# A change to a kernel

A Trainium2 kernel in raw Bass. Each change is traced through the code before it is run; then its result is given, and at the end why.

## The inputs

From the reference program:

~~~python
kernel_name = 'mk_conv_preact_d2_conv_nchw192_r2_4ca40f'
~~~

The reference program's inputs, by name, type and shape:

~~~text
x: float32 [4, 96, 128, 128]
L0_conv_ln_w: float32 [96]
L0_conv_ln_b: float32 [96]
L0_conv_q_w: float32 [96, 96]
L0_conv_q_dw: float32 [96, 1, 3, 3]
L0_conv_kv_w: float32 [48, 96]
L0_conv_kv_dw: float32 [48, 1, 3, 3]
L0_conv_proj_w: float32 [96, 96]
L0_conv_temperature: float32 [8, 1, 1]
L1_conv_w1: float32 [96, 96, 1, 1]
L1_conv_w3: float32 [96, 96, 3, 3]
L1_conv_w5: float32 [96, 96, 5, 5]
L1_conv_wd: float32 [96, 96, 3, 3]
L1_conv_wf: float32 [96, 384, 1, 1]
~~~

## The kernel

This version passes the check below. Parts that the changes do not touch are left out, as marked.

~~~python
from contextlib import ExitStack
import concourse.bass as bass
from concourse import mybir
def build_program(nc, x, ln_w, ln_b, q_w, q_dw, kv_w, kv_dw, proj_w, temperature, w1, w3, w5, wd, wf, out):
    f32, f16, bf16, i32 = mybir.dt.float32, mybir.dt.float16, mybir.dt.bfloat16, mybir.dt.int32
    ALU = mybir.AluOpType
    ACT = mybir.ActivationFunctionType
    AX = mybir.AxisListType
    B, C, H, W = x.shape
    P = 128
    HEADS, GROUPS = 8, 32
    CG = C // GROUPS
    KV = kv_w.shape[0]
    KC = KV // 2
    HD = C // HEADS
    CO = C + KV
    QK = C + KC
    EPS = 1e-5
    BANK = 512
    AR = BANK // W
    AT = H // AR
    AD = 4
    NP = CO + C
    DC = 6
    DK = CO // DC
    DM = 3 * DC
    BW = 129
    GR = 8
    GS = H // GR
    VP = 32
    LR = 8
    LS = H // LR
    XL = LR * W // BANK
    UG = 4
    TAPS = 25
    YSCALE = 32.0
    WTOP = 2048.0
    OR = 3
    BPU = 4
    UR = OR * BPU
    UNITS = -(-H // UR)
    LASTB = -(-(H - (UNITS - 1) * UR) // OR)
    LASTR = H - (UNITS - 1) * UR
    HC = W // 2
    PC = HC + 2
    RW = 2 * PC
    NPT = 5
    PLAIN = NPT * RW
    BLK = PLAIN + NPT * PC
    PART = 2 * (RW + PC)
    PARTS = ((0, 2 * RW, PART), (PART, PART + 3 * RW, BLK))
    plain_at = lambda p: (p - 3) * RW if p > 2 else PART + p * RW
    sum_at = lambda p: 2 * RW + (p - 3) * PC if p > 2 else PART + 3 * RW + p * PC
    YR = UR + 2
    SLOTS = 2 * (BPU + 1)
    KIND_TAPS = (2, 3, 3)
    KIND_AT = (0, 2, 5)
    PLANE_AT = (None, 0, PC)
    POINTS = (4, 3, 1, 0, 2)
    SECOND = {0: 5, 1: 6, 3: 7, 4: 8}
    NRT = 9
    NLOW = NPT + 2 * NRT
    BANKS = ((0, 2, 4, 6, 0), (2, 4, 0, 6, 2))
    KCOL = 256
    unit_blocks = lambda u: LASTB if u == UNITS - 1 else BPU
    ctx = ExitStack()
    with ctx:
        def sb(name, shape, dt=f32):
            return ctx.enter_context(nc.sbuf_tensor(name, shape, dt))
        START = 4
        counted = []
        def sem(name):
            counted.append(ctx.enter_context(nc.semaphore(name)))
            return counted[-1]
        def plain_sem(name):
            return ctx.enter_context(nc.semaphore(name))
        X = sb("X", [C, H * W])
        WORK = CO * H
        region = sb("region", [P, 26478])
        Q = region[:, 0:WORK].rearrange("p (c h) -> p c h", c=CO)
# ... lines 81 to 87 left out
        FOLDED_AT = (2 * 8 * NRT + NLOW) * C // 2 - 5 * 5 * C
        folded = W32[:, FOLDED_AT:].rearrange("p (y n) -> p y n", y=5)
        proj = sb("proj", [C, NP])
        V = sb("V", [P, 3, 3 * CO])
# ... lines 92 to 101 left out
        ps = ctx.enter_context(nc.psum_tensor("ps", [P, 8, BANK], f32))
# ... lines 103 to 111 left out
        T = work[:, 1940:1940 + 2 * DM * BW].rearrange("p (i m x) -> p i m x", i=2, m=DM)
        vT = work[:, 1940:1940 + AT * P]
        S = work[:, 0:2 * GR * QK].rearrange("p (i r c) -> p i r c", i=2, r=GR)
        vs = work[:, 6040:6040 + 2 * GR * VP].rearrange("p (i r c) -> p i r c", i=2, r=GR)
        Qf = region[:, 0:WORK]
        RING = SLOTS * BLK
        ring = lambda k: region[:, k * RING // 2:(k + 1) * RING // 2].bitcast(f16).rearrange("p (s e) -> p s e", e=BLK)
        hi, hi2, lo = (ring(k) for k in range(3))
        LOW_AT = 3 * RING // 2
        CSUM_AT = LOW_AT + BPU * BLK // 2
        PLN_AT = CSUM_AT + BPU * NPT * PC
        Y2_AT = PLN_AT + BPU * PLAIN
        ACC_AT = Y2_AT + YR * RW
        OB_AT = ACC_AT + 3 * UR * HC
# ... lines 126 to 128 left out
        acc = f32at(ACC_AT, 3 * UR * HC).rearrange("p (i c n) -> p i c n", i=OR, c=3)
        LOWF_AT, PLNF_AT, Y2F_AT = LOW_AT, Y2_AT - 5 * PLAIN, ACC_AT
        YF = 5 * OR + 2
        assert LOWF_AT + 5 * BLK // 2 <= PLNF_AT and Y2F_AT + YF * RW <= OB_AT + UR * W
        def buffers(u):
            nb = 5 if u == 0 else unit_blocks(u)
            low_at, pln_at, y2_at, cs_at = (LOWF_AT, PLNF_AT, Y2F_AT, Y2F_AT) if u == 0 else (LOW_AT, PLN_AT, Y2_AT, CSUM_AT)
            low = region[0:C, low_at:low_at + nb * BLK // 2].bitcast(f16).rearrange("p (k e) -> p k e", e=BLK)
            pln = f32at(pln_at, nb * PLAIN).rearrange("p (k e) -> p k e", e=PLAIN)
            y2 = f32at(y2_at, (OR * nb + 2) * RW).rearrange("p (r e) -> p r e", e=RW)
            if u == 0:
                cs = [f32at(at, 5 * n * PC).rearrange("p (k e) -> p k e", k=5) for at, n in ((Y2F_AT + YF * RW, 2), (Y2F_AT, 3))]
            else:
                whole = f32at(cs_at, nb * NPT * PC).rearrange("p (k e) -> p k e", k=nb)
                cs = [whole[:, :, 3 * PC:], whole[:, :, 0:3 * PC], whole]
            return nb, low, pln, y2, cs
        def new_slots(u, i):
            return (0, 5) if u == 0 else (5 * i + 1, 5 * i + 1 + unit_blocks(u))
# ... lines 147 to 165 left out
        def col(i, n=C):
            return small[0:n, i:i + 1]
        LNW, LNB, TEMP, MEAN, VAR, MG, DEV, VG, RSTD, SA, SBI, AMAX, POW, WSC, OSC, DIAG, RN, NMX, DEN, RDEN, RES0 = range(21)
        GMAX, FMAX = 25, 26
        SUM, SQ, SHIFT, SPARE, MEAN2, NSH = 31, 32, 33, 34, 35, 36
        OSC_MHALF, OSC_MSIXTH, OSC_SIXTH, OSC_THIRD, OSC_THIRDS, OSC_HALF = range(37, 43)
        OSCS = ((OSC, 1.0), (OSC_MHALF, -0.5), (OSC_MSIXTH, -1.0 / 6), (OSC_SIXTH, 1.0 / 6), (OSC_THIRD, 1.0 / 3),
                (OSC_THIRDS, 2.0 / 3), (OSC_HALF, 0.5))
        def pair(name):
            return [sem(name + "0"), sem(name + "1")]
# ... lines 176 to 215 left out
        s_zero = sem("zero_rows")
        s_pl = sem("row_planes")
        s_eta = sem("neighbour_differences")
        s_h = sem("high_parts")
        s_l = sem("low_parts")
        s_ext = pair("parts_placed")
        s_extlo = pair("low_parts_placed")
        s_dup = pair("shared_block_copied")
        s_firstp = pair("first_unit_placed")
        s_firstlo = pair("first_unit_low_parts_placed")
        EXT, EXTLO, DUP, FIRSTP, FIRSTLO = 2 * 16, 8 * 16, 6 * 16, 2 * 16, 5 * 16
        NPLACES = 14
        s_cv = sem("convolved_point")
        s_t1 = sem("first_point_copied")
        s_acc = sem("output_steps")
        s_res = sem("residual_added")
        s_out = sem("output_written")
        NPL, NH, NL, NCV, NACC = 8, 8, 4, 5, 9
        s_wt = plain_sem("weights_placed")
        NLOADS = 13
        N_RES, N_AMAX, N_GMAX, N_WSC = 7, 8, 10, 14
        N_COPIES = 4
        N_TURNED = 3 * (3 + 2)
        N_SPLIT = 12 + NRT * 6 + 1
        NPOOL = 17
        N_MEAN, N_VG, N_AFF = 1, 4, 7
        N_PRE, N_PPRE = 7, 2
        N_DIAG, N_SCALED, N_NMX, N_ATT, N_MBLK = 4, 6, 9, 11, 12
        SETS = AT // 4
        N_MEAN2 = N_MBLK + 3
        N_VG2, N_AFF2 = N_MEAN2 + 6, N_MEAN2 + 9
        N_MEANN = N_AFF2 + 3
        N_VGN, N_AFFN = N_MEANN + 6, N_MEANN + 9
        NST, NPST = N_AFFN, 6
        block = ctx.enter_context(nc.Block())
        class Steps:
            def __init__(self, s, base=0):
                self.s, self.base, self.n = s, base, 0
            def done(self, ins):
                ins.then_inc(self.s, 1)
                self.n += 1
            def value(self):
                return self.base + self.n
        @block.sync
        def _(sync):
            loads = [
                (qw, q_w), (kvw, kv_w), (pw, proj_w),
# ... lines 263 to 277 left out
            for dst, src in loads:
                sync.dma_start(dst, src).then_inc(s_w, 16)
            assert len(loads) == NLOADS
            for m in range(LS):
                sync.dma_start(X[:, m * LR * W:(m + 1) * LR * W],
                               x[0:1, :, m * LR:(m + 1) * LR, :].rearrange("o c h w -> (o c) (h w)")).then_inc(s_first[m // UG], 16)
            def stage_rows(b, c, j, free):
                sync.wait_ge(s_ns, b * AT + free + START)
                sync.dma_start(stage[j], x[bass.ds((b + 1) % B, 1), :, c * AR:(c + 1) * AR, :]
                               .rearrange("o c h w -> (o c) (h w)")).then_inc(s_nl[j], 16)
            def place_weights():
                sync.wait_ge(s_split, N_SPLIT)
                places = [(wh[C:P], wh[0:32]), (wl[C:P], wh[32:64])]
                for q in range(2):
                    places.append((wp[32 * q:32 * q + 32, 0:NPT, :], wh[64:C, 0:NPT, q, :]))
                    places.append((wp[64 + 32 * q:96 + 32 * q, 0:2, :], wh[64:C, NPT:NPT + 2, q, :]))
                    places.append((wp[64 + 32 * q:96 + 32 * q, 3:5, :], wh[64:C, NPT + 2:NPT + 4, q, :]))
                for ck in (1, 2):
                    at = NPT + NRT * (ck - 1)
                    for q in range(3):
                        places.append((wp[32 * q:32 * q + 32, at:at + NRT, :], wh[64:C, :, KIND_AT[ck] + q, :]))
                for dst, src in places:
                    sync.dma_start(dst, src).then_inc(s_wt, 16)
                assert len(places) == NPLACES
            def place_groups(signal, dst, low, at, m, k, part):
                x, z, end = PARTS[part]
                last = z - x
                sync.dma_start(dst[64:96, :, x:z - 2], low[64:96, :, x + 2:z]).then_inc(signal, 16)
                sync.dma_start(lo[64:96, at:at + m, z:end], low[64:96, k:k + m, z:end]).then_inc(signal, 16)
                sync.dma_start(lo[96:P, at:at + m, z:end - 1], low[64:96, k:k + m, z + 1:end]).then_inc(signal, 16)
            def place_first(b, part):
                low = buffers(0)[1]
                x, end = PARTS[part][0], PARTS[part][2]
                signal = s_firstp[part]
                sync.wait_ge(s_l, b * UNITS * NL + 2 * part + 2 + START)
                sync.dma_start(hi[C:P, 0:5, x:end], low[0:32, :, x:end]).then_inc(signal, 16)
                sync.dma_start(hi2[C:P, 0:5, x:end], low[32:64, :, x:end]).then_inc(signal, 16)
                sync.dma_start(lo[0:32, 0:5, x:end], low[64:96, :, x:end]).then_inc(s_firstlo[part], 16)
                sync.dma_start(lo[32:64, 0:5, x:end - 1], low[64:96, :, x + 1:end]).then_inc(s_firstlo[part], 16)
                place_groups(s_firstlo[part], lo[:, 0:5], low, 0, BPU, 1, part)
            def place_low(b, u):
                i = u % 2
                nb, low = buffers(u)[0:2]
                a, e = new_slots(u, i)
                flat = lambda t: t.rearrange("p s e -> p (s e)")
                sync.wait_ge(s_l, (b * UNITS + u + 1) * NL + START)
                sync.dma_start(flat(hi[C:P, a:e]), flat(low[0:32])).then_inc(s_ext[i], 16)
                sync.dma_start(flat(hi2[C:P, a:e]), flat(low[32:64])).then_inc(s_ext[i], 16)
                sync.dma_start(flat(lo[0:32, a:e]), flat(low[64:96])).then_inc(s_extlo[i], 16)
                sync.dma_start(flat(lo[32:64, a:e])[:, 0:nb * BLK - 1], flat(low[64:96])[:, 1:nb * BLK]).then_inc(s_extlo[i], 16)
                for part in range(2):
                    place_groups(s_extlo[i], lo[:, a:e], low, 5 * i, nb, 0, part)
            def write_out(b, u):
                r = LASTR if u == UNITS - 1 else UR
                rows = slice(u * UR, u * UR + r)
                sync.wait_ge(s_res, b * UNITS + u + 1 + START)
                sync.dma_start(out[bass.ds(b, 1), :, rows, :].rearrange("o c h w -> (o c) (h w)"), ob[:, 0:r * W]).then_inc(s_out, 16)
                with sync.If(b < B - 1):
                    sync.dma_start(X[:, u * UR * W:(u * UR + r) * W],
                                   x[bass.ds((b + 1) % B, 1), :, rows, :].rearrange("o c h w -> (o c) (h w)")) \
                        .then_inc(s_xlast if u == UNITS - 1 else s_x, 16)
            with sync.Fori(0, B) as b:
                sync.wait_ge(s_q, (b + 1) * AT + START)
                for c in range(AT):
                    stage_rows(b, c, c % 3, c - 2)
                with sync.If(b < 1):
                    place_weights()
                place_first(b, 0)
                place_first(b, 1)
                place_low(b, 1)
                for u in range(UNITS):
                    if u + 2 < UNITS:
                        place_low(b, u + 2)
                    write_out(b, u)
            sync.wait_ge(s_out, B * UNITS * 16 + START)
        @block.gpsimd
        def _(pool):
            n = [0]
            def link(ins):
                n[0] += 1
                ins.then_inc(s_pool0, 1)
                pool.wait_ge(s_pool0, n[0])
# ... lines 360 to 404 left out
                def step(ins):
                    split.done(ins)
                    pool.wait_ge(s_split, split.value())
                pool.wait_ge(s_fold, N_COPIES + 5)
                h = [folded[:, y].rearrange("p (x c) -> p x c", x=5) for y in range(5)]
                def add(a, b_):
                    step(pool.tensor_tensor(wrow, a, b_, ALU.add))
                    return wrow
                def take(a, b_):
                    step(pool.tensor_tensor(wrow, a, b_, ALU.subtract))
                    return wrow
                def columns(rt, row):
                    pairs = row[:, 0:4].rearrange("p (k x) c -> p k x c", x=2)
                    odd, even = pairs[:, :, 1], pairs[:, :, 0]
                    step(pool.tensor_copy(fast[:, 0:2], odd))
                    step(pool.tensor_copy(fast[:, 2:8:5], row[:, 0:5:4]))
                    step(pool.tensor_tensor(fast[:, 3:5], row[:, 2:5:2], odd, ALU.subtract))
                    step(pool.tensor_tensor(fast[:, 5:7], even, odd, ALU.subtract))
                    step(pool.tensor_copy(wh[0:C, rt], fast))
                    step(pool.tensor_tensor(wl[0:C, rt], fast, wh[0:C, rt], ALU.subtract))
# ... lines 425 to 450 left out
                def residual(u, r):
                    pool.wait_ge(s_acc, (b * UNITS + u + 1) * NACC + START)
                    pool.tensor_tensor(ob[:, 0:r * W], ob[:, 0:r * W], X[:, bass.ds(u * UR * W, r * W)], ALU.add).then_inc(s_res, 1)
                def differences(u, whole):
                    n = b * UNITS + u
                    nb, _, pln, y2, _ = buffers(whole)
                    rows = y2.rearrange("p r e -> p (r e)")
                    at = lambda r: rows[:, r * RW:r * RW + nb * OR * RW].rearrange("p (k e) -> p k e", k=nb)[:, :, 0:2 * RW]
                    pool.wait_ge(s_h, n * NH + START)
                    pool.wait_ge(s_l, n * NL + START)
                    pool.wait_ge(s_y2, n + 1 + START)
                    pool.tensor_tensor(pln[:, :, 3 * RW:PLAIN], at(2), at(1), ALU.subtract).then_inc(s_eta, 1)
# ... lines 463 to 474 left out
        def _(pe):
# ... lines 476 to 510 left out
            pe.wait_ge(s_fold, N_COPIES + 5)
            def keep_warm(bank, count):
                for _ in range(count):
                    mm(ps[:, bank, 0:P], ident[:], ident[:], start=True, stop=True)
            def group_mean(st, moment, ready, at):
                pe.wait_ge(s_st, ready + START)
                st.done(mm(ps[0:C, 7, at:at + 1], gmean[:], col(moment), start=True, stop=True))
            NEXT_AT = 500
# ... lines 519 to 525 left out
            with pe.Fori(0, B) as b:
                st = Steps(s_pst, N_PPRE + b * NPST)
                sv = N_PRE + b * NST
                pe.wait_ge(s_acc, b * UNITS * NACC + START)
                keep_warm(0, 2)
                with pe.Fori(0, AT // AD) as t4:
                    for i in range(AD):
# ... lines 533 to 535 left out
                        for r in range(AR):
                            last = mm(ps[:, 2 * i + r // 2, r % 2 * 256:r % 2 * 256 + NP], y1[:, i, r * W:(r + 1) * W],
                                      proj[:], start=True, stop=True)
                        last.then_inc(s_pa, 1)
                pe.wait_ge(s_pq, b * AT + AT - AD + 1 + START)
                keep_warm(0, 27)
# ... lines 542 to 581 left out
                for k in range(SETS):
                    for j in range(AR):
                        if k >= 2:
                            pe.wait_ge(s_x1, (b * SETS + k - 2) * AR + j + 1 + START)
                        mm(ps[0:C, 4 * (k % 2) + j, :], mblk[VP * j:VP * (j + 1), :],
                           vT[VP * j:VP * (j + 1), k * BANK:(k + 1) * BANK], start=True, stop=True).then_inc(s_o, 1)
                pe.wait_ge(s_x1, (b * SETS + SETS - 1) * AR + START)
                keep_warm(0, 22)
                group_mean(st, MEAN2, sv + N_MEAN2, 0)
                keep_warm(0, 4)
                group_mean(st, VG, sv + N_VG2, 0)
                keep_warm(0, 64)
                def unit(u, i, k2, first, blocks, between):
                    n = b * UNITS + u
                    at = 5 * i
                    for g, p in enumerate(POINTS):
                        bank = BANKS[i][g]
                        if g == 0:
                            if first:
                                pe.wait_ge(s_wt, NPLACES * 16)
                                pe.wait_ge(s_h, n * NH + 4 + START)
                                pe.wait_ge(s_firstp[0], (b + 1) * FIRSTP + START)
                            else:
                                pe.wait_ge(s_dup[1 - i], (b * 5 + k2 + i) * DUP + START)
                                pe.wait_ge(s_h, (n + 1) * NH + START)
                                pe.wait_ge(s_ext[i], (b * 5 + k2 + i) * EXT + START)
                            pe.wait_ge(s_acc, (n - 1) * NACC + 5 + START)
                        elif g == 1 + i:
                            pe.wait_ge(s_acc, (n - 1) * NACC + 7 + START)
                        elif g == 4:
                            pe.wait_ge(s_t1, n + 1 + START)
                        if first and g == 2:
                            pe.wait_ge(s_h, n * NH + 8 + START)
                            pe.wait_ge(s_firstp[1], (b + 1) * FIRSTP + START)
                        split, late = first and g in (0, 2), []
                        for c, ck in enumerate((1, 2, 0)):
                            o = ps[0:C, bank:bank + 2, :].rearrange("p b n -> p (b n)")[:, ck * KCOL:ck * KCOL + blocks * HC]
                            def window(t, rows, second, x):
                                a = (sum_at(p) if ck == 0 else plain_at(p) + PLANE_AT[ck]) + x
                                return t[0:rows, at + second:at + second + blocks, a:a + HC]
# ... lines 622 to 632 left out
                                for rt, second in rts:
                                    steps.append((wp[0:96, NPT + NRT * (ck - 1) + rt, :], window(lo, 96, second, 0)))
                            if split and ck == 0:
                                pe.wait_ge(s_firstlo[g // 2], (b + 1) * FIRSTLO + START)
                                for at_, w, src in late:
                                    mm(at_, w, src, start=False, stop=True, skip_group_check=True)
                            for k, (w, src) in enumerate(steps):
                                if split and ck > 0 and k >= n_high:
                                    late.append((o, w, src))
                                    continue
                                if g == 0 and c == 0 and k == n_high and not first:
                                    pe.wait_ge(s_extlo[i], (b * 5 + k2 + i) * EXTLO + START)
                                last = mm(o, w, src, start=k == 0, stop=k == len(steps) - 1, skip_group_check=split and ck > 0)
                        last.then_inc(s_cv, 1)
                        if g in between:
                            between[g]()
                def next_mean():
                    pe.wait_ge(s_acc, (b * UNITS + UNITS - 2) * NACC + 7 + START)
                    group_mean(st, MEAN, sv + N_MEANN, NEXT_AT)
                unit(0, 0, 0, True, BPU, {})
# ... lines 653 to 657 left out
                unit(UNITS - 1, 0, k2 + 1, False, LASTB,
                     {0: next_mean, 1: lambda: group_mean(st, VG, sv + N_VGN, NEXT_AT),
                      2: lambda: pe.wait_ge(s_sqrt, b * 3 + 4 + START)})
                assert st.n == NPST
        @block.scalar
        def _(act):
# ... lines 664 to 674 left out
            NEXT_AT = 500
            def deviation(products, at):
                act.wait_ge(s_pst, products + START)
                act.activation(col(RSTD), ps[0:C, 7, at:at + 1], ACT.Sqrt, bias=epsc[0:C]).then_inc(s_sqrt, 1)
            deviation(N_PPRE, 0)
            with act.Fori(0, B) as b:
# ... lines 681 to 683 left out
                def normed(t, i):
                    act.wait_ge(s_pa, b * AT + t + 1 - AD + START)
                    act.activation(y1[:, i, :], X[:, bass.ds(t * BANK, BANK)], ACT.Identity,
                                   bias=col(SBI), scale=col(SA)).then_inc(s_y1, 1)
                def squares(t, i):
                    act.wait_ge(s_pa, b * AT + t + 1 + START)
                    act.wait_ge(s_vr, b * AT + t - 1 + START)
                    act.activation(sq[:, i % 2], ps[:, 2 * i:2 * i + 2, :].rearrange("p b (r c) -> p (b r) c", r=2)[:, :, CO:NP],
                                   ACT.Square, scale=float(C) ** -0.5).then_inc(s_sq, 1)
                def deviations(t, i):
                    act.wait_ge(s_vr, b * AT + t + 1 + START)
                    act.activation(sd[:, i, :], vr[:, i, :], ACT.Sqrt, bias=epsc[:]).then_inc(s_sd, 1)
# ... lines 696 to 698 left out
                def quad(t4):
                    for i in range(AD):
                        squares(t4 * AD + i, i)
                        normed(t4 * AD + AD + i, i)
                        deviations(t4 * AD + i, i)
# ... lines 704 to 710 left out
                def evict(k2, i):
                    act.wait_ge(s_dw, b * DK + k2 * 2 + i + 1 + START)
                    act.activation(Q[:, bass.ds((k2 * 2 + i) * DC, DC), :].rearrange("p (k c) h -> p k (c h)", k=2),
                                   ps[:, 4 + 2 * i:6 + 2 * i, 0:3 * H], ACT.Copy).then_inc(s_qd, 1)
                def next_sums(c, j, loads, first=False):
                    act.wait_ge(s_nl[j], loads * 16 + START)
                    total = act.activation(ps[0:C, j, :], stage[j], ACT.Copy, accum_out=nsums[:, bass.ds(c, 1)])
                    if first:
                        total.then_inc(s_nsh, 1)
                        act.wait_ge(s_nsh, b * 2 + 1 + START)
                        act.activation(col(NSH), nsums[:, 0:1], ACT.Copy, scale=-1.0 / BANK).then_inc(s_nsh, 1)
                        act.wait_ge(s_nsh, b * 2 + 2 + START)
                    act.wait_ge(s_ns, b * AT + c + START)
                    act.activation(ps[0:C, 3, :], stage[j], ACT.Square, bias=col(NSH),
                                   accum_out=nsums[:, bass.ds(AT + c, 1)]).then_inc(s_ns, 1)
                def pair_of(k2, count, first=False):
                    evict(k2, 0)
                    for j in range(count):
                        if j == 1:
                            evict(k2, 1)
                        next_sums(k2 * 3 + j, j, b * (11 if j < 2 else 10) + k2 + 1, first and j == 0)
                    if count < 2:
                        evict(k2, 1)
# ... lines 734 to 763 left out
                FIRST_ACT = 9
                def rows_normed(u, whole):
                    y2 = buffers(whole)[3]
                    first, r = (0, FIRST_ACT) if whole == 0 else (u * UR + 1, YR if whole < UNITS - 1 else LASTR - 1)
                    src = X[:, 0:r * W] if whole == 0 else X[:, bass.ds(first * W, r * W)]
                    y2 = y2[:, 2:2 + r] if whole == 0 else y2[:, 0:r]
                    act.activation(y2.rearrange("p r (c j) -> p r c j", c=2)[:, :, :, 1:1 + HC],
                                   src.rearrange("p (r j c) -> p r c j", j=HC, c=2),
                                   ACT.Identity, bias=col(SBI), scale=col(SA)).then_inc(s_y2, 1)
                def highs(u, i, whole, midway=None):
                    n = b * UNITS + u
                    nb, _, pln, _, cs = buffers(whole)
                    a, e = new_slots(whole, i)
                    def copied(part):
                        x, z, end = PARTS[part]
                        act.wait_ge(s_h, n * NH + 4 * part + 2 + START)
                        act.activation(hi2[0:C, a:e, x:z], hi[0:C, a:e, x:z], ACT.Copy).then_inc(s_h, 1)
                        act.activation(hi2[0:C, a:e, z:end], hi[0:C, a:e, z:end], ACT.Copy).then_inc(s_h, 1)
                    def plain(dst, part):
                        x, z, end = PARTS[part]
                        src = pln[:, :, 3 * RW:PLAIN] if part == 0 else pln[:, :, 0:3 * RW]
                        act.activation(dst[0:C, a:e, x:z], src, ACT.Copy).then_inc(s_h, 1)
                    def sums(dst, part):
                        x, z, end = PARTS[part]
                        src = cs[part]
                        act.activation(dst[0:C, a:e, z:end], src, ACT.Copy).then_inc(s_h, 1)
                    if whole == 0:
                        for part in range(2):
                            act.wait_ge(s_pl, n * NPL + (3, 7)[part] + START)
                            plain(hi, part)
                            act.wait_ge(s_pl, n * NPL + (4, 8)[part] + START)
                            sums(hi, part)
                            if part:
                                midway()
                            copied(part)
                    else:
                        act.wait_ge(s_pl, n * NPL + 6 + START)
                        plain(hi, 1)
                        plain(hi, 0)
                        act.wait_ge(s_pl, n * NPL + 8 + START)
                        for dst in (hi, hi2):
                            if dst is hi2:
                                if midway:
                                    midway()
                                plain(hi2, 1)
                                plain(hi2, 0)
                            sums(dst, 0)
                            sums(dst, 1)
                def copy_shared(u, i, k2, first):
                    n = b * UNITS + u
                    at, to = 5 * i + BPU, 5 * (1 - i)
                    if first:
                        act.wait_ge(s_h, (n + 1) * NH + START)
                        for part in range(2):
                            act.wait_ge(s_firstp[part], (b + 1) * FIRSTP + START)
                            act.wait_ge(s_firstlo[part], (b + 1) * FIRSTLO + START)
                    else:
                        act.wait_ge(s_ext[i], (b * 5 + k2 + i) * EXT + START)
                        act.wait_ge(s_extlo[i], (b * 5 + k2 + i) * EXTLO + START)
                    act.wait_ge(s_cv, n * NCV + START)
                    for t, rows, x, end in ((hi, slice(0, P), 0, BLK), (hi2, slice(0, P), 0, BLK),
                                            (lo, slice(0, 64), 0, PART - 1), (lo, slice(0, 64), PART, BLK - 1),
                                            (lo, slice(64, 96), 0, 2 * RW - 2), (lo, slice(64, 96), PART, PART + 3 * RW - 2)):
                        act.dma_start(t[rows, to, x:end], t[rows, at, x:end]).then_inc(s_dup[i], 16)
                def first_point(u, i, blocks):
                    n = b * UNITS + u
                    bank = BANKS[i][0]
                    act.wait_ge(s_cv, n * NCV + 1 + START)
                    act.wait_ge(s_acc, n * NACC + START)
                    act.activation(acc[:, 1, :, 0:blocks * HC],
                                   ps[0:C, bank:bank + 2, :].rearrange("p b n -> p (b n)")[:, 0:3 * KCOL]
                                   .rearrange("p (c n) -> p c n", c=3)[:, :, 0:blocks * HC],
                                   ACT.Copy, scale=col(OSC_MHALF)).then_inc(s_t1, 1)
                def window(m, i, k2, whole):
                    n = b * UNITS + m
                    if whole > 1:
                        act.wait_ge(s_pl, n * NPL + 6 + START)
                    if whole > 1:
                        rows_normed(m + 1, whole)
                    act.wait_ge(s_cv, n * NCV + START)
                    if whole > 1:
                        act.wait_ge(s_dup[1 - i], (b * 5 + k2 + i) * DUP + START)
                    if whole == 1:
                        highs(m + 1, 1 - i, whole, lambda: first_point(m, i, BPU))
                    else:
                        highs(m + 1, 1 - i, whole)
                    copy_shared(m, i, k2, whole == 1)
                    if whole > 1:
                        first_point(m, i, BPU)
                act.wait_ge(s_st, sv + N_AFF2 + START)
                rows_normed(0, 0)
                highs(0, 0, 0, lambda: rows_normed(1, 1))
                window(0, 0, 0, 1)
                with act.Fori(0, (UNITS - 3) // 2) as k2:
                    window(k2 * 2 + 1, 1, k2, 2)
                    window(k2 * 2 + 2, 0, k2 + 1, 2)
# ... lines 860 to 863 left out
        def _(dve):
            v = nc.vector
            setup = Steps(s_dv)
            def link(steps, ins):
                steps.done(ins)
                dve.wait_ge(steps.s, steps.value())
# ... lines 870 to 879 left out
            def statistics(m):
                for k in range(XL):
                    v.bn_stats(stats[:, bass.ds(m * XL + k, 1), :].rearrange("p o s -> p (o s)"),
                               X[:, bass.ds((m * XL + k) * BANK, BANK)]).then_inc(s_bn, 1)
            def first_statistics(k):
                dve.wait_ge(s_first[k], UG * 16)
                with dve.Fori(k * UG, (k + 1) * UG) as m:
                    statistics(m)
# ... lines 888 to 909 left out
            NEXT_AT = 500
            def spread_of(st, pst, mean, spread, at):
                dve.wait_ge(s_pst, pst + 1 + START)
                link(st, v.tensor_copy(col(MG), ps[0:C, 7, at:at + 1]))
                link(st, v.tensor_tensor(col(DEV), col(mean), col(MG), ALU.subtract))
                link(st, v.scalar_tensor_tensor(col(VG), col(DEV), col(DEV), col(VAR), ALU.mult, spread))
            def affine(st, root, scale):
                dve.wait_ge(s_sqrt, root + START)
                link(st, v.reciprocal(col(RSTD), col(RSTD)))
                link(st, v.tensor_scalar(col(SA), col(RSTD), scale, None, ALU.mult))
                st.done(v.scalar_tensor_tensor(col(SBI), col(MG), -1.0, col(SA), ALU.mult, ALU.mult))
            def moments(st, source, mean, shift):
                link(st, v.tensor_reduce(col(SUM), source[:, 0:AT], AX.X, ALU.add))
                link(st, v.tensor_scalar(col(SHIFT), col(SUM), -1.0 / (H * W) if shift == MEAN else 1.0 / (H * W), col(shift),
                                         ALU.mult, ALU.add))
                link(st, v.tensor_scalar(col(mean), col(SUM), 1.0 / (H * W), None, ALU.mult))
            def squares_of(st, source):
                link(st, v.tensor_reduce(col(SQ), source[:, AT:], AX.X, ALU.add))
                link(st, v.tensor_scalar(col(VAR), col(SQ), 1.0 / (H * W), None, ALU.mult))
                link(st, v.scalar_tensor_tensor(col(VAR), col(SHIFT), col(SHIFT), col(VAR), ALU.mult, ALU.subtract))
# ... lines 930 to 936 left out
            with dve.Fori(0, B) as b:
# ... lines 938 to 940 left out
                def variances(t, i):
                    dve.wait_ge(s_sq, b * AT + t + 1 + START)
                    v.tensor_reduce(vr[:, i, :], sq[:, i % 2], AX.X, ALU.add).then_inc(s_vr, 1)
                def scaled(t, i):
                    n = b * AT + t
                    dve.wait_ge(s_sd, n + 1 + START)
                    v.reciprocal(rr[:, i, :], sd[:, i, :]).then_inc(s_rr, 1)
                    dve.wait_ge(s_rr, n + 1 + START)
                    dve.wait_ge(s_q, n - 1 + START)
                    v.tensor_tensor(pq[:, i % 2], ps[:, 2 * i:2 * i + 2, :].rearrange("p b (r c) -> p (b r) c", r=2)[:, :, 0:CO],
                                    rr[:, i, :].unsqueeze(2).broadcast_to([P, AR, CO]), ALU.mult).then_inc(s_pq, 1)
# ... lines 952 to 1024 left out
                def planes(u, whole):
# ... lines 1026 to 1029 left out
                    at = lambda r, count: rows[:, r * RW:r * RW + nb * OR * RW].rearrange("p (k e) -> p k e", k=nb)[:, :, 0:count * RW]
                    done = lambda k: dve.wait_ge(s_pl, n * NPL + k + START)
                    dve.wait_ge(s_l, n * NL + START)
                    dve.wait_ge(s_y2, n + 1 + START)
                    if whole == 0:
                        dve.wait_ge(s_y2v, b + 1 + START)
                    if whole == 1:
                        dve.wait_ge(s_h, (n - 1) * NH + 6 + START)
                    if whole > 1:
                        dve.wait_ge(s_eta, b * (UNITS - 2) + u - 1 + START)
                    flat = pln.rearrange("p k e -> p (k e)").rearrange("p (q e) -> p q e", e=RW)
                    def wide(steps=1):
                        v.tensor_tensor(pln[:, :, 0:3 * RW], at(2, 3), at(0, 3), ALU.subtract).then_inc(s_pl, steps)
                    def narrow():
                        v.tensor_tensor(pln[:, :, 3 * RW:PLAIN], at(2, 2), at(1, 2), ALU.subtract).then_inc(s_pl, 1)
                    def point_0_and_inf():
                        v.scalar_tensor_tensor(slot(0), slot(0), -2.0, slot(1), ALU.mult, ALU.add).then_inc(s_pl, 1)
                        v.scalar_tensor_tensor(slot(2), slot(1), -2.0, slot(2), ALU.mult, ALU.add).then_inc(s_pl, 1)
                    def points_1():
                        v.scalar_tensor_tensor(slot(3), slot(3), -2.0, slot(4), ALU.mult, ALU.add).then_inc(s_pl, 1)
                        v.scalar_tensor_tensor(slot(4), at(1, 1), -2.0, slot(4), ALU.mult, ALU.add).then_inc(s_pl, 1)
                    def column_sums(part):
                        p0, p1 = ((3, 5), (0, 3))[part]
                        pairs = pln[:, :, p0 * RW:p1 * RW].rearrange("p k (q e) -> p k q e", e=RW)
                        v.tensor_tensor(cs[part].rearrange("p k (q j) -> p k q j", j=PC),
                                        pairs[:, :, :, PC:RW], pairs[:, :, :, 1:1 + PC], ALU.add).then_inc(s_pl, 1)
# ... lines 1056 to 1069 left out
                    else:
                        if whole == 1:
                            narrow()
                        wide(1 if whole == 1 else 2)
                        if whole == 1:
                            done(1)
                        points_1()
                        done(2)
                        point_0_and_inf()
                        done(6)
                        if whole == 1:
                            for part in range(2):
                                dve.wait_ge(s_firstp[part], (b + 1) * FIRSTP + START)
                                dve.wait_ge(s_firstlo[part], (b + 1) * FIRSTLO + START)
                        v.tensor_tensor(cs[2].rearrange("p k (q j) -> p (k q) j", j=PC), flat[:, :, PC:RW], flat[:, :, 1:1 + PC],
                                        ALU.add).then_inc(s_pl, 2)
                def lows(u, i, k2, whole, part=None):
# ... lines 1087 to 1089 left out
                    if whole > 1:
                        dve.wait_ge(s_ext[1 - i], (b * 5 + k2) * EXT + START)
                        dve.wait_ge(s_extlo[1 - i], (b * 5 + k2) * EXTLO + START)
                    def low_of(x, end, src):
                        v.tensor_tensor(low[:, :, x:end], src, hi[0:C, a:e, x:end], ALU.subtract).then_inc(s_l, 1)
                    def plain(part, high):
                        x, z, end = PARTS[part]
                        dve.wait_ge(s_h, n * NH + high + START)
                        low_of(x, z, pln[:, :, 3 * RW:PLAIN] if part == 0 else pln[:, :, 0:3 * RW])
                    def sums(part, high):
                        x, z, end = PARTS[part]
                        dve.wait_ge(s_h, n * NH + high + START)
                        low_of(z, end, cs[part])
                    if whole == 0:
                        plain(part, 4 * part + 1)
                        dve.wait_ge(s_pl, n * NPL + 4 * part + 4 + START)
                        sums(part, 4 * part + 2)
                    else:
                        plain(1, 1)
                        plain(0, 2)
                        dve.wait_ge(s_pl, (n + 1) * NPL + START)
                        sums(0, 3)
                        sums(1, 4)
                def product(i, g, blocks):
                    bank = BANKS[i][g]
                    return ps[0:C, bank:bank + 2, :].rearrange("p b n -> p (b n)")[:, 0:3 * KCOL] \
                        .rearrange("p (c n) -> p c n", c=3)[:, :, 0:blocks * HC]
                def first_rows(u, i, blocks):
                    n = b * UNITS + u
                    row = lambda r: acc[:, r, :, 0:blocks * HC]
                    step = lambda dst, g, factor, src: v.scalar_tensor_tensor(
                        row(dst), product(i, g, blocks), col(factor), row(src), ALU.mult, ALU.add).then_inc(s_acc, 1)
                    dve.wait_ge(s_t1, n + 1 + START)
                    dve.wait_ge(s_cv, n * NCV + 2 + START)
                    step(2, 1, OSC_MSIXTH, 1)
                    step(1, 1, OSC_SIXTH, 1)
                    dve.wait_ge(s_cv, n * NCV + 3 + START)
                    dve.wait_ge(s_acc, n * NACC + 1 + START)
                    step(0, 2, OSC_SIXTH, 2)
                    dve.wait_ge(s_acc, n * NACC + 2 + START)
                    step(1, 2, OSC_THIRD, 1)
                    step(2, 2, OSC_THIRDS, 2)
                def last_rows(u, i, blocks):
                    n = b * UNITS + u
                    row = lambda r: acc[:, r, :, 0:blocks * HC]
                    step = lambda dst, g, factor: v.scalar_tensor_tensor(
                        row(dst), product(i, g, blocks), col(factor), row(dst), ALU.mult, ALU.add).then_inc(s_acc, 1)
                    dve.wait_ge(s_cv, n * NCV + 4 + START)
                    dve.wait_ge(s_acc, n * NACC + 5 + START)
                    step(0, 3, OSC_HALF)
                    dve.wait_ge(s_cv, n * NCV + 5 + START)
                    step(2, 4, OSC)
                def outputs(u, blocks):
                    n = b * UNITS + u
                    grid = ob.rearrange("p (k i j c) -> p c i k j", i=OR, j=HC, c=2)[:, :, :, 0:blocks]
                    kind = lambda c: acc[:, :, c, 0:blocks * HC].rearrange("p i (k j) -> p i k j", j=HC)
                    dve.wait_ge(s_acc, n * NACC + 7 + START)
                    dve.wait_ge(s_out, n * 16 + START)
                    for c in range(2):
                        v.tensor_tensor(grid[:, c], kind(1 + c), kind(0), ALU.add).then_inc(s_acc, 1)
                def window(m, i, k2, whole):
                    planes(m + 1, whole)
                    last_rows(m - 1, 1 - i, BPU)
                    lows(m + 1, 1 - i, k2 + i, whole)
                    outputs(m - 1, BPU)
                    first_rows(m, i, BPU)
                FIRST_ACT = 9
# ... lines 1157 to 1180 left out
_INS = ['x', 'L0_conv_ln_w', 'L0_conv_ln_b', 'L0_conv_q_w', 'L0_conv_q_dw', 'L0_conv_kv_w', 'L0_conv_kv_dw',
        'L0_conv_proj_w', 'L0_conv_temperature', 'L1_conv_w1', 'L1_conv_w3', 'L1_conv_w5', 'L1_conv_wd', 'L1_conv_wf']
def kernel(**inputs):
# ... lines 1184 to 1189 left out
    for name in _INS:
        a = _np.ascontiguousarray(inputs[name])
        arrays[f"in_{name}_dram"] = a
        args.append(nc.dram_tensor(f"in_{name}_dram", a.shape, _mybir.dt.from_np(a.dtype), kind="ExternalInput").ap())
    shape = inputs['x'].shape
    args.append(nc.dram_tensor("out_0_dram", shape, _mybir.dt.float32, kind="ExternalOutput").ap())
# ... lines 1196 to 1199 left out
~~~

## The check

Each version is built for the chip and then run in the instruction-level simulator with its race detector on. The run must end, and the outputs must be finite and agree with the reference within bounds. A version can fail by a data race, a semaphore race, a deadlock, NaN or inf, wrong values, a read of memory that it has not written, or a refusal by the build. The simulator fills memory that was never written with NaN and refuses most reads of bytes that still belong to an earlier tile.

## Change 1, to the kernel above

~~~diff
--- before.py
+++ after.py
@@ -60,14 +60,14 @@
     SECOND = {0: 5, 1: 6, 3: 7, 4: 8}
     NRT = 9
     NLOW = NPT + 2 * NRT
-    BANKS = ((0, 2, 4, 6, 0), (2, 4, 0, 6, 2))
+    BANKS = ((0, 4, 2, 6, 0), (2, 4, 0, 6, 2))
     KCOL = 256
     unit_blocks = lambda u: LASTB if u == UNITS - 1 else BPU
     ctx = ExitStack()
     with ctx:
         def sb(name, shape, dt=f32):
             return ctx.enter_context(nc.sbuf_tensor(name, shape, dt))
-        START = 4
+        START = 8
         counted = []
         def sem(name):
             counted.append(ctx.enter_context(nc.semaphore(name)))
@@ -230,7 +230,7 @@
         s_acc = sem("output_steps")
         s_res = sem("residual_added")
         s_out = sem("output_written")
-        NPL, NH, NL, NCV, NACC = 8, 8, 4, 5, 9
+        NPL, NH, NL, NCV, NACC = 8, 8, 4, 5, 11
         s_wt = plain_sem("weights_placed")
         NLOADS = 13
         N_RES, N_AMAX, N_GMAX, N_WSC = 7, 8, 10, 14
@@ -256,6 +256,24 @@
                 self.n += 1
             def value(self):
                 return self.base + self.n
+        def place_groups(queue, signal, dst, low, at, m, k, part):
+            x, z, end = PARTS[part]
+            last = z - x
+            queue.dma_start(dst[64:96, :, x:z - 2], low[64:96, :, x + 2:z]).then_inc(signal, 16)
+            queue.dma_start(lo[64:96, at:at + m, z:end], low[64:96, k:k + m, z:end]).then_inc(signal, 16)
+            queue.dma_start(lo[96:P, at:at + m, z:end - 1], low[64:96, k:k + m, z + 1:end]).then_inc(signal, 16)
+        def place_first(queue, b, part, tiles=True, groups=True):
+            low = buffers(0)[1]
+            x, end = PARTS[part][0], PARTS[part][2]
+            signal = s_firstp[part]
+            queue.wait_ge(s_l, b * UNITS * NL + 2 * part + 2 + START)
+            if tiles:
+                queue.dma_start(hi[C:P, 0:5, x:end], low[0:32, :, x:end]).then_inc(signal, 16)
+                queue.dma_start(hi2[C:P, 0:5, x:end], low[32:64, :, x:end]).then_inc(signal, 16)
+                queue.dma_start(lo[0:32, 0:5, x:end], low[64:96, :, x:end]).then_inc(s_firstlo[part], 16)
+                queue.dma_start(lo[32:64, 0:5, x:end - 1], low[64:96, :, x + 1:end]).then_inc(s_firstlo[part], 16)
+            if groups:
+                place_groups(queue, s_firstlo[part], lo[:, 0:5], low, 0, BPU, 1, part)
         @block.sync
         def _(sync):
             loads = [
@@ -299,22 +317,6 @@
                 for dst, src in places:
                     sync.dma_start(dst, src).then_inc(s_wt, 16)
                 assert len(places) == NPLACES
-            def place_groups(signal, dst, low, at, m, k, part):
-                x, z, end = PARTS[part]
-                last = z - x
-                sync.dma_start(dst[64:96, :, x:z - 2], low[64:96, :, x + 2:z]).then_inc(signal, 16)
-                sync.dma_start(lo[64:96, at:at + m, z:end], low[64:96, k:k + m, z:end]).then_inc(signal, 16)
-                sync.dma_start(lo[96:P, at:at + m, z:end - 1], low[64:96, k:k + m, z + 1:end]).then_inc(signal, 16)
-            def place_first(b, part):
-                low = buffers(0)[1]
-                x, end = PARTS[part][0], PARTS[part][2]
-                signal = s_firstp[part]
-                sync.wait_ge(s_l, b * UNITS * NL + 2 * part + 2 + START)
-                sync.dma_start(hi[C:P, 0:5, x:end], low[0:32, :, x:end]).then_inc(signal, 16)
-                sync.dma_start(hi2[C:P, 0:5, x:end], low[32:64, :, x:end]).then_inc(signal, 16)
-                sync.dma_start(lo[0:32, 0:5, x:end], low[64:96, :, x:end]).then_inc(s_firstlo[part], 16)
-                sync.dma_start(lo[32:64, 0:5, x:end - 1], low[64:96, :, x + 1:end]).then_inc(s_firstlo[part], 16)
-                place_groups(s_firstlo[part], lo[:, 0:5], low, 0, BPU, 1, part)
             def place_low(b, u):
                 i = u % 2
                 nb, low = buffers(u)[0:2]
@@ -326,7 +328,7 @@
                 sync.dma_start(flat(lo[0:32, a:e]), flat(low[64:96])).then_inc(s_extlo[i], 16)
                 sync.dma_start(flat(lo[32:64, a:e])[:, 0:nb * BLK - 1], flat(low[64:96])[:, 1:nb * BLK]).then_inc(s_extlo[i], 16)
                 for part in range(2):
-                    place_groups(s_extlo[i], lo[:, a:e], low, 5 * i, nb, 0, part)
+                    place_groups(sync, s_extlo[i], lo[:, a:e], low, 5 * i, nb, 0, part)
             def write_out(b, u):
                 r = LASTR if u == UNITS - 1 else UR
                 rows = slice(u * UR, u * UR + r)
@@ -342,8 +344,8 @@
                     stage_rows(b, c, c % 3, c - 2)
                 with sync.If(b < 1):
                     place_weights()
-                place_first(b, 0)
-                place_first(b, 1)
+                place_first(sync, b, 0)
+                place_first(sync, b, 1, groups=False)
                 place_low(b, 1)
                 for u in range(UNITS):
                     if u + 2 < UNITS:
@@ -526,7 +528,7 @@
             with pe.Fori(0, B) as b:
                 st = Steps(s_pst, N_PPRE + b * NPST)
                 sv = N_PRE + b * NST
-                pe.wait_ge(s_acc, b * UNITS * NACC + START)
+                pe.wait_ge(s_acc, (b * UNITS - 1) * NACC + 7 + START)
                 keep_warm(0, 2)
                 with pe.Fori(0, AT // AD) as t4:
                     for i in range(AD):
@@ -586,7 +588,7 @@
                         mm(ps[0:C, 4 * (k % 2) + j, :], mblk[VP * j:VP * (j + 1), :],
                            vT[VP * j:VP * (j + 1), k * BANK:(k + 1) * BANK], start=True, stop=True).then_inc(s_o, 1)
                 pe.wait_ge(s_x1, (b * SETS + SETS - 1) * AR + START)
-                keep_warm(0, 22)
+                keep_warm(0, 8)
                 group_mean(st, MEAN2, sv + N_MEAN2, 0)
                 keep_warm(0, 4)
                 group_mean(st, VG, sv + N_VG2, 0)
@@ -606,14 +608,14 @@
                                 pe.wait_ge(s_h, (n + 1) * NH + START)
                                 pe.wait_ge(s_ext[i], (b * 5 + k2 + i) * EXT + START)
                             pe.wait_ge(s_acc, (n - 1) * NACC + 5 + START)
-                        elif g == 1 + i:
+                        elif g == 2:
                             pe.wait_ge(s_acc, (n - 1) * NACC + 7 + START)
                         elif g == 4:
                             pe.wait_ge(s_t1, n + 1 + START)
                         if first and g == 2:
                             pe.wait_ge(s_h, n * NH + 8 + START)
                             pe.wait_ge(s_firstp[1], (b + 1) * FIRSTP + START)
-                        split, late = first and g in (0, 2), []
+                        split, late = g == 0 or first and g == 2, []
                         for c, ck in enumerate((1, 2, 0)):
                             o = ps[0:C, bank:bank + 2, :].rearrange("p b n -> p (b n)")[:, ck * KCOL:ck * KCOL + blocks * HC]
                             def window(t, rows, second, x):
@@ -633,15 +635,16 @@
                                 for rt, second in rts:
                                     steps.append((wp[0:96, NPT + NRT * (ck - 1) + rt, :], window(lo, 96, second, 0)))
                             if split and ck == 0:
-                                pe.wait_ge(s_firstlo[g // 2], (b + 1) * FIRSTLO + START)
+                                if first:
+                                    pe.wait_ge(s_firstlo[g // 2], (b + 1) * FIRSTLO + START)
+                                else:
+                                    pe.wait_ge(s_extlo[i], (b * 5 + k2 + i) * EXTLO + START)
                                 for at_, w, src in late:
                                     mm(at_, w, src, start=False, stop=True, skip_group_check=True)
                             for k, (w, src) in enumerate(steps):
                                 if split and ck > 0 and k >= n_high:
                                     late.append((o, w, src))
                                     continue
-                                if g == 0 and c == 0 and k == n_high and not first:
-                                    pe.wait_ge(s_extlo[i], (b * 5 + k2 + i) * EXTLO + START)
                                 last = mm(o, w, src, start=k == 0, stop=k == len(steps) - 1, skip_group_check=split and ck > 0)
                         last.then_inc(s_cv, 1)
                         if g in between:
@@ -829,7 +832,7 @@
                     n = b * UNITS + u
                     bank = BANKS[i][0]
                     act.wait_ge(s_cv, n * NCV + 1 + START)
-                    act.wait_ge(s_acc, n * NACC + START)
+                    act.wait_ge(s_acc, (n - 1) * NACC + 9 + START)
                     act.activation(acc[:, 1, :, 0:blocks * HC],
                                    ps[0:C, bank:bank + 2, :].rearrange("p b n -> p (b n)")[:, 0:3 * KCOL]
                                    .rearrange("p (c n) -> p c n", c=3)[:, :, 0:blocks * HC],
@@ -853,6 +856,7 @@
                 act.wait_ge(s_st, sv + N_AFF2 + START)
                 rows_normed(0, 0)
                 highs(0, 0, 0, lambda: rows_normed(1, 1))
+                place_first(act, b, 1, tiles=False)
                 window(0, 0, 0, 1)
                 with act.Fori(0, (UNITS - 3) // 2) as k2:
                     window(k2 * 2 + 1, 1, k2, 2)
@@ -1035,8 +1039,8 @@
                         dve.wait_ge(s_y2v, b + 1 + START)
                     if whole == 1:
                         dve.wait_ge(s_h, (n - 1) * NH + 6 + START)
-                    if whole > 1:
-                        dve.wait_ge(s_eta, b * (UNITS - 2) + u - 1 + START)
+                    if whole == UNITS - 1:
+                        dve.wait_ge(s_zero, b + 1 + START)
                     flat = pln.rearrange("p k e -> p (k e)").rearrange("p (q e) -> p q e", e=RW)
                     def wide(steps=1):
                         v.tensor_tensor(pln[:, :, 0:3 * RW], at(2, 3), at(0, 3), ALU.subtract).then_inc(s_pl, steps)
@@ -1073,9 +1077,15 @@
                         wide(1 if whole == 1 else 2)
                         if whole == 1:
                             done(1)
-                        points_1()
-                        done(2)
-                        point_0_and_inf()
+                        if whole > 1:
+                            done(2)
+                            point_0_and_inf()
+                            dve.wait_ge(s_eta, b * (UNITS - 2) + u - 1 + START)
+                            points_1()
+                        else:
+                            points_1()
+                            done(2)
+                            point_0_and_inf()
                         done(6)
                         if whole == 1:
                             for part in range(2):
@@ -1121,6 +1131,7 @@
                         row(dst), product(i, g, blocks), col(factor), row(src), ALU.mult, ALU.add).then_inc(s_acc, 1)
                     dve.wait_ge(s_t1, n + 1 + START)
                     dve.wait_ge(s_cv, n * NCV + 2 + START)
+                    dve.wait_ge(s_acc, n * NACC + START)
                     step(2, 1, OSC_MSIXTH, 1)
                     step(1, 1, OSC_SIXTH, 1)
                     dve.wait_ge(s_cv, n * NCV + 3 + START)
@@ -1142,11 +1153,12 @@
                 def outputs(u, blocks):
                     n = b * UNITS + u
                     grid = ob.rearrange("p (k i j c) -> p c i k j", i=OR, j=HC, c=2)[:, :, :, 0:blocks]
-                    kind = lambda c: acc[:, :, c, 0:blocks * HC].rearrange("p i (k j) -> p i k j", j=HC)
+                    kind = lambda rows, c: acc[:, rows, c, 0:blocks * HC].rearrange("p i (k j) -> p i k j", j=HC)
                     dve.wait_ge(s_acc, n * NACC + 7 + START)
                     dve.wait_ge(s_out, n * 16 + START)
-                    for c in range(2):
-                        v.tensor_tensor(grid[:, c], kind(1 + c), kind(0), ALU.add).then_inc(s_acc, 1)
+                    for rows in (slice(1, 2), slice(0, 3, 2)):
+                        for c in range(2):
+                            v.tensor_tensor(grid[:, c, rows], kind(rows, 1 + c), kind(rows, 0), ALU.add).then_inc(s_acc, 1)
                 def window(m, i, k2, whole):
                     planes(m + 1, whole)
                     last_rows(m - 1, 1 - i, BPU)
~~~

### Trace

1. The hunks, in order.
- `BANKS[0]` becomes `(0, 4, 2, 6, 0)`: PSUM pairs of even units. `START` goes 4 to 8: base of the counted semaphores.
- `NACC` 9 to 11: `s_acc` steps per unit.
- `place_groups` and `place_first` move out of the sync block and take a queue, `tiles` and `groups`. Sync keeps the tiles of part 1; the scalar queue takes its three group copies (`s_firstlo[1]`).
- PE: batch-start wait on `s_acc` weakened; `keep_warm` 22 to 8; the count-7 wait moves to `g == 2`; every `g == 0` is now `split`, so the `s_extlo` wait moves.
- Scalar: `first_point` waits count 9 of the previous unit.
- `planes`: the `s_eta` wait is later, `s_zero` is new, order swapped for `whole > 1`.
- `first_rows`: one more `s_acc` wait. `outputs`: four row-split instructions.

2. Sizes. C=96, H=W=128 and a region of 26478 fit: HC=64, PC=66, RW=132, BLK=990, RING=9900, LOW_AT=14850, PLN_AT=18150, Y2_AT=20790, ACC_AT=22638, OB_AT=24942, and 24942+1536=26478. UNITS=11, LASTB=3, LASTR=8.

3. Does NACC match? `first_rows` gives 2+3=5, `last_rows` 2 (counts 6 and 7), `outputs` 2×2=4 (8 to 11). Total 11. `residual` waits `(b*UNITS+u+1)*NACC`, the full count. The most negative new targets at n=0 are -11+5+8=2, 4 and 6, all below the base 8. They pass at once, as first-unit waits must. The lines that raise the counted semaphores to START are left out; they have the name START to use.

4. PSUM, even unit (i=0). g0 takes banks 0,1, last used by the odd unit's g2, read at counts 3 to 5; g0 waits 5. g1 takes 4,5, previously read by counts 1 and 2; covered. g2 takes 2,3, previously the odd unit's g4, read at count 7; `elif g == 2` waits 7. g3 takes 6,7, read at count 6; covered. g4 takes 0,1 again and waits `s_t1`.

5. Odd unit (i=1). g0 takes 2,3, which the even unit's g2 now owns, read at 3 to 5; the wait of 5 covers it. g1 takes 4,5, covered. g2 takes 0,1, the even unit's g4, read at 7; covered. g4 takes 2,3 after `s_t1`. `first_point` reads bank 0 or 2 while `last_rows` of the other parity reads 6 and 2 or 0: distinct banks. No collision found.

6. The split at g=0 of later units: could a start flag erase a partial sum? ck=1 occupies columns 256..511 of the first bank, ck=0 columns 0..255 of the same bank, ck=2 the second bank. The Trainium skill (PSUM page) says `first_mm` clears the bits of the whole bank. Order is ck 1 high, ck 2 high, then the `late` matmuls with `start=False`, and only afterwards ck=0's first matmul. The clear comes after both sums are finished. `late` tuples store built operands, so loop variables cannot change them. The definition of `n_high` is left out; it was already used as the boundary for these units.

7. Low reads at g=0: every deferred step, and all of ck=0, come after `pe.wait_ge(s_extlo[i], ...)`. High steps need `s_ext`, `s_h` and `s_dup`, waited at the top. `last` is ck=0's final matmul, and matmuls complete in order, so `s_cv` is sound.

8. Batch-start wait. Unit 10's count 7 means every product has been read, including bank 0 by `step(2, 4, OSC)`. What is lost is ordering against `outputs(10)` reading acc. Could scalar's `sq` overwrite acc? If `work` starts at WORK (18432 for CO=144), acc sits at offset 4206. Two `pq`, two `sq` and four `y1` total 1152+768+2048=3968 words, which fits below that. The allocations are left out, so this stays a small open risk. Vector's own queue order is not enough for its writes over acc; those after `scaled` stand behind its wait on `s_rr`, which Vector itself raises after `outputs`.

9. `first_point` writes acc row 1. Its previous readers are the outputs with `slice(1, 2)`, counts 8 and 9. The wait is for 9. Rows 0 and 2 are read by 10 and 11, and the first writer of row 2, `step(2, 1, ...)`, now waits `n * NACC`. Row 0 is written later still. At n=0 this equals START and passes. The row-1 write cannot meet a remaining reader.

10. The new operands: `slice(0, 3, 2)` gives i=2, k=4 (3 at the end), j=64, three free dimensions as before. Steps in slices already occur in `fast[:, 2:8:5]`. The two row sets cover rows 0,1,2 of each block, both column kinds. All SBUF on Vector; legal.

11. Moved copies. Scalar waits `s_l >= b*44+4+START` after `highs(0,...)`. Vector's part-1 lows need `s_h` counts 5 and 6, which `plain(hi,1)` and `sums(hi,1)` post before that wait. No cycle. Count on `s_firstlo[1]`: 2 from sync, 3 from scalar, 80 = FIRSTLO. All readers wait for the full amount, so the two queues cannot mislead a wait. `copy_shared` comes later on the same scalar queue and waits for it. The source `low` is protected by the waits in `planes(1)` before the cs write. Destinations, `lo` partitions 64..127, are disjoint from sync's 0..63.

12. `planes` for u>=2: `wide` no longer follows `s_eta`, through which Pool had supplied `s_h n*NH`. Could it overwrite pln slots 0 to 2 while scalar still copies to hi2 (h counts 5, 6)? `s_l` covers only h 1 to 4. But `s_y2 >= n+1` is posted by `rows_normed(u)`, issued in window(u-1), after `highs(u-1)` in window(u-2). The skill calls ScalarE strict FIFO, so its completion follows those reads. For u=1 the explicit `s_h ... + 6` remains.

13. Pool writes pln[3RW:] while `wide` and `point_0_and_inf` touch slots 0 to 2: disjoint. `done(2)` is met by wide's step of 2, then 4, then the `s_eta` wait, then `points_1` to 6. Scalar's overwrite of y2 waits 6, hence includes Pool's read of y2. Scalar `plain` also waits 6. Nothing printed waits at 3 to 5 in this case.

14. Last unit: `wide` reads y2 rows to 10, while `rows_normed` fills 0..6. Rows 7..10 are Pool's zeros; the new `s_zero >= b+1+START` orders them if the semaphore counts once per batch for that memset. The memset line is left out. The wait itself names that semaphore and cannot exceed one increment per batch.

15. `keep_warm` 8 changes only time. `next_mean` waits unit 9's count 7 under the new NACC, so bank 7 is free; `s_sqrt` is still waited before g3.

16. Weighing: no certain fault. Unseen are the allocation of `sq` against acc and the increments of `s_zero`. The riskiest new access is `wide` over pln ahead of `s_eta`, closed by `dve.wait_ge(s_y2, n + 1 + START)` with scalar's in-order execution. The forecast is a pass, with a data race as the likeliest alternative.

Verdict before the run: it passes the check (chance of passing: 84 in 100).

### Result

The version passed the check. It also gave the right result on a Trainium2 chip.

## Why change 1 passed

A near version failed with a data race:

~~~text
RaceCondition: Single-core race (core 0)
READ(region) without proper synchronization with prior op WRITE(region) which is Pool instruction #153, but this READ is only synchronized with Pool instructions through #151.
Prior Instruction I-1097 :  PL Memset out=[dt.float32@region_set+21714:[[26478, 96], [1, 528]]] mode=Const constant=0  update:S[zero_rows]++1
Current Instruction I-5013 : DVE TensorTensor out=[dt.float32@region_set+18150:[[26478, 96], [660, 3], [1, 396]]] in=[dt.float32@region_set+21054:[[26478, 96], [1, 1188]], dt.float32@region_set+20790:[[26478, 96], [1, 1188]]] op=AluOpType.subtract  update:S[row_planes]+=2
~~~

From that version to this one:

~~~diff
--- before.py
+++ after.py
@@ -1040,4 +1040,6 @@
                     if whole == 1:
                         dve.wait_ge(s_h, (n - 1) * NH + 6 + START)
+                    if whole == UNITS - 1:
+                        dve.wait_ge(s_zero, b + 1 + START)
                     flat = pln.rearrange("p k e -> p (k e)").rearrange("p (q e) -> p q e", e=RW)
                     def wide(steps=1):
~~~

For the last unit (u=10, nb=3), `wide` in `planes` reads `at(2, 3)` and `at(0, 3)`. The first starts at float 20790 + 2*132 = 21054 and covers 1188 floats, rows 2 to 10. `rows_normed` fills only LASTR-1 = 7 rows, 0 to 6. Rows 7 to 10 come from a Pool memset at 21714 = 20790 + 7*132, with 528 = 4*132 floats.

In the passing kernel the wait on `s_eta` stood before `wide`. The message implies that it also covered the memset; the Pool lines that order memset and `differences` are left out. The change moves that wait behind `wide` and `point_0_and_inf`. `s_y2` comes from Scalar and does not order this memset.

What keeps it right is `if whole == UNITS - 1: dve.wait_ge(s_zero, b + 1 + START)`. The near version lacks just these lines. Its message names the pair: the memset, Pool #153, updating `zero_rows`, and the `wide` subtract reading 21054 and 20790, synchronized with Pool only through #151.

The deciding rule comes from the message, and the skill's architecture page agrees: engines synchronize only through semaphores. The `s_zero` line makes Vector wait on the count that the memset posts. This version also gave the right result on a chip.

The trace in hindsight. The forecast was right. Step 14 decided it: it found rows 7 to 10 as Pool's zeros and named the new `s_zero` wait as what orders them. The result settles step 14's doubt about the `s_zero` increments: the near message shows the memset updating `zero_rows` by 1. Step 8's doubt, `sq` against `acc`, rested on left-out allocations and a supposed start of `work`; the race detector found nothing there. Step 6 relied on the left-out definition of `n_high`. Step 16 ranked `wide` writing `pln` as the riskiest access; the near run broke on its reads of the zeroed `y2` rows.

To carry over. When a semaphore wait is moved behind an instruction, list every write of that engine that the wait had covered, padding memsets included, and check the last short unit, whose reads may reach rows that another engine fills.
